# A change to a kernel

A Trainium2 kernel in raw Bass. Each change is traced through the code before it is run; then its result is given, and at the end why.

## The inputs

From the reference program:

~~~python
kernel_name = 'mk_lm_tower_d4_tok_ids512_r4_46eee4'
~~~

The reference program's inputs, by name, type and shape:

~~~text
x: int32 [2, 1024]
L0_tok_feature_table: float32 [121, 37]
L0_tok_special_embed: float32 [4, 128]
L0_tok_W1: float32 [37, 64]
L0_tok_b1: float32 [64]
L0_tok_W2: float32 [64, 128]
L0_tok_b2: float32 [128]
L0_attn_Wq: float32 [128, 128]
L0_attn_bq: float32 [128]
L0_attn_Wk: float32 [128, 128]
L0_attn_bk: float32 [128]
L0_attn_Wv: float32 [128, 128]
L0_attn_bv: float32 [128]
L0_ffn_fc1_w: float32 [512, 128]
L0_ffn_fc1_b: float32 [512]
L0_ffn_fc2_w: float32 [64, 512]
L0_ffn_fc2_b: float32 [64]
L1_attn_w_attn: float32 [128, 1544]
L1_attn_w_proj: float32 [512, 128]
L1_ffn_ln_g: float32 [128]
L1_ffn_ln_b: float32 [128]
L1_ffn_w_r: float32 [8, 128]
L1_ffn_b_r: float32 [8]
L1_ffn_W1: float32 [8, 128, 512]
L1_ffn_b1: float32 [8, 512]
L1_ffn_W2: float32 [8, 512, 128]
L1_ffn_b2: float32 [8, 128]
L2_attn_w_qkv: float32 [384, 128]
L2_attn_w_proj: float32 [128, 128]
L2_attn_b_proj: float32 [128]
L2_ffn_pos_w: float32 [128, 1, 3]
L2_ffn_pos_b: float32 [128]
L2_ffn_qkv_w: float32 [384, 128]
L2_ffn_qkv_b: float32 [384]
L2_ffn_wo_w: float32 [128, 128]
L2_ffn_wo_b: float32 [128]
L3_attn_Lambda_re: float32 [64]
L3_attn_Lambda_im: float32 [64]
L3_attn_B: float32 [64, 128, 2]
L3_attn_C: float32 [128, 64, 2]
L3_attn_D: float32 [128]
L3_attn_log_step: float32 [64]
L3_ffn_gate_w: float32 [128, 16]
L3_ffn_gate_b: float32 [16]
L3_ffn_shared_w1: float32 [128, 192]
L3_ffn_shared_b1: float32 [192]
L3_ffn_shared_w2: float32 [96, 128]
L3_ffn_shared_b2: float32 [128]
L3_ffn_shared_act: float32 [5]
L3_ffn_expert_w1: float32 [16, 128, 192]
L3_ffn_expert_b1: float32 [16, 192]
L3_ffn_expert_w2: float32 [16, 96, 128]
L3_ffn_expert_b2: float32 [16, 128]
L3_ffn_expert_act: float32 [16, 5]
~~~

## The kernel

This version passes the check below. Parts that the changes do not touch are left out, as marked.

~~~python
from contextlib import ExitStack
import numpy as np
import concourse.bass as bass
from concourse import mybir
F32 = mybir.dt.float32
I32 = mybir.dt.int32
ACT = mybir.ActivationFunctionType
ALU = mybir.AluOpType
AX = mybir.AxisListType
P = 128
D = 128
B = 2
S = 1024
N = B * S
TILES = N // P
CH = S // P
BF16 = mybir.dt.bfloat16
VOC = 121
# ... lines 19 to 23 left out
    def sem(name):
        m.signals.append(nc.alloc_semaphore(prefix + name))
        return m.signals[-1]
# ... lines 27 to 68 left out
SCORE_UNITS = 10
SCORES = [("near", 0, 0), ("near", 1, 0), ("mid", 1, 0), ("near", 2, 0), ("far", 2, 0), ("far", 2, 1),
# ... lines 71 to 77 left out
        sem = signals(nc, m, f"{name}_")
# ... lines 79 to 130 left out
def load_stage(nc, m, w):
    with ExitStack() as ctx:
        def raw(name, shape, dt=F32):
            return ctx.enter_context(nc.sbuf_tensor(f"raw_{name}", shape, dt))
        sem = signals(nc, m, "")
# ... lines 136 to 178 left out
        def _(act):
            for i, (_, dst) in enumerate(jobs):
                act.wait_ge(turned, i + 1)
                r, c = dst.shape
                act.activation(dst, ps[0:r, i % 8, 0:c], ACT.Copy).then_inc(copied, 1)
# ... lines 184 to 193 left out
def stage_l0_tables(nc, m, w):
    with ExitStack() as ctx:
        def sb(name, shape, dt=F32):
            return ctx.enter_context(nc.sbuf_tensor(f"l0_{name}", shape, dt))
        sem = signals(nc, m, "l0_")
# ... lines 199 to 206 left out
        rden = sb("rden", [VOC, B])
# ... lines 208 to 218 left out
        SC = float(D) ** -0.5
# ... lines 220 to 250 left out
        def _(act):
            act.wait_ge(pe_step, 1)
            act.activation(featT[:, :], ps_a[0:37, 0:VOC], ACT.Copy).then_inc(act_step, 1)
            act.wait_ge(pe_step, 2)
            act.activation(m.w1f[:, :], ps_f[:, :], ACT.Copy).then_inc(act_step, 1)
# ... lines 256 to 260 left out
            act.activation(emb_nT[:, :], ps_e[:, 0:VOC], ACT.Copy).then_inc(act_step, 1)
# ... lines 262 to 266 left out
            for b in range(B):
                act.activation(prob[:, b, :], ps_s[0:VOC, b * VOC:(b + 1) * VOC], ACT.Exp, bias=nmx[:, b:b + 1],
                               scale=SC).then_inc(act_step, 1)
            act.wait_ge(pe_step, 12)
            act.activation(probT[:, :, :].rearrange("p b v -> p (b v)"), ps_f[0:VOC, 0:B * VOC], ACT.Copy).then_inc(act_step, 1)
# ... lines 272 to 338 left out
def stage_l0_ffn(nc, m, w):
    NP = N // 2
    with ExitStack() as ctx:
        def sb(name, shape, dt=F32):
            return ctx.enter_context(nc.sbuf_tensor(f"l0f_{name}", shape, dt))
        sem = signals(nc, m, "l0f_")
# ... lines 345 to 351 left out
        ps_o = ctx.enter_context(nc.psum_tensor("l0f_ps_o", [P, 2, BANK], F32))
        pairs_summed, pairs_copied = sem("pairs_summed"), sem("pairs_copied")
        hid_ready, hid_done, out_ready, out_done, dup = (sem(x) for x in ("hid_ready", "hid_done", "out_ready", "out_done", "dup"))
# ... lines 355 to 357 left out
        def _(pe):
# ... lines 359 to 379 left out
            for t in range(TILES):
# ... lines 381 to 387 left out
                if t % 4 == 3:
                    ins.then_inc(out_ready, 1)
        @block.scalar
        def _(act):
            for b in range(B):
                act.wait_ge(pairs_summed, b + 1)
                act.activation(sT[:, b * BANK:(b + 1) * BANK], ps_s[:, b, :], ACT.Copy).then_inc(pairs_copied, 1)
# ... lines 395 to 400 left out
        def _(dve):
# ... lines 402 to 404 left out
            dve.tensor_scalar(fc2_bd[:, :].rearrange("p (d two) -> p d two", two=2),
                              m.fc2_b[:, :].unsqueeze(2).broadcast_to([1, 64, 2]), 0.5, None, ALU.mult).then_inc(dup, 1)
# ... lines 407 to 409 left out
            for g in range(TILES // 4):
                dve.wait_ge(out_ready, g + 1)
                dve.tensor_copy(m.h[:, 4 * g:4 * g + 4, :], ps_o[:, g % 2, :].rearrange("p (t d) -> p t d", t=4)).then_inc(out_done, 1)
# ... lines 413 to 417 left out
        def sb(name, shape, dt=F32):
            return ctx.enter_context(nc.sbuf_tensor(f"l1_{name}", shape, dt))
# ... lines 420 to 428 left out
def l1_gates(nc, m, r):
    with ExitStack() as ctx:
        def sb(name, shape, dt=F32):
            return ctx.enter_context(nc.sbuf_tensor(f"l1g_{name}", shape, dt))
        sem = signals(nc, m, "l1g_")
# ... lines 434 to 469 left out
        def _(pool):
# ... lines 471 to 477 left out
            pool.tensor_copy(r.pick[:, :, :], rows[:, :].unsqueeze(2).broadcast_to([P, RET_H, P])).then_inc(picked, 1)
            pool.tensor_copy(r.pickquad[:, :, :].rearrange("p q (h x) -> p (q h) x", x=32),
                             rows[:, :].unsqueeze(2).broadcast_to([P, RET_H, 32])).then_inc(picked, 1)
        @block.scalar
        def _(act):
            act.wait_ge(dve_step, 2)
            act.activation(u[:, :], w1[:, :], ACT.Exp, scale=-1.0).then_inc(act_step, 1)
# ... lines 485 to 532 left out
def l1_heads(nc, m, r):
    FAR, MID, NEAR = 0, 1, 2
    RING = 3
    with ExitStack() as ctx:
        def sb(name, shape, dt=F32):
            return ctx.enter_context(nc.sbuf_tensor(f"l1h_{name}", shape, dt))
        sem = signals(nc, m, "l1h_")
# ... lines 540 to 546 left out
        rden = sb("rden", [P, 2 * P])
# ... lines 548 to 611 left out
        def _(pe):
# ... lines 613 to 668 left out
            def values(n, u):
# ... lines 670 to 676 left out
                last = u == SCORE_UNITS - 1 or SCORES[u + 1][1] != c
# ... lines 678 to 696 left out
        def _(dve):
# ... lines 698 to 742 left out
            def norm(n, c):
# ... lines 744 to 747 left out
                dve.tensor_scalar(rden[:, :], yps[:, 1, 0:2 * P], 1e-6, None, ALU.max).then_inc(den_step, 1)
                dve.wait_ge(den_step, 2 * (4 * n + c) + 1)
                dve.reciprocal(rden[:, :], rden[:, :]).then_inc(den_step, 1)
                dve.wait_ge(den_step, 2 * (4 * n + c) + 2)
                dve.tensor_tensor(yT[:, c % 2, :, :], yps[:, 0, :].rearrange("p (z t) -> p z t", z=2),
                                  rden[:, :].unsqueeze(1).broadcast_to([P, 2, 2 * P]), ALU.mult).then_inc(normed, 1)
            def out(n, c, bank):
# ... lines 755 to 757 left out
                hh = m.h[:, (n // 2) * CH + 2 * c:(n // 2) * CH + 2 * c + 2, :]
                dve.tensor_tensor(hh, hh, bank[:, 0:256].rearrange("p (e d) -> p e d", e=2), ALU.add).then_inc(added, 1)
# ... lines 760 to 771 left out
        def _(act):
            aux_at = [0]
            def scores(n, u):
# ... lines 775 to 779 left out
                act.activation(score[:, job % RING, :, 0:width], work[:, :, 0:width], ACT.Square, scale=float(RET_D) ** -0.5).then_inc(squared, 1)
            def fade_(n, k, bank):
# ... lines 782 to 788 left out
                def past(level, a, width, ref):
                    return act.activation(fade[:, level, t0 + a:t0 + a + width], bank[:, a:a + width], ACT.Exp, bias=down[:, ref:ref + 1],
                                          scale=0.5)
                if k == 2:
                    act.activation(fade[:, FAR, 0:BANK], bank, ACT.Exp, bias=up[:, 3:4], scale=-0.5).then_inc(fade_ready, 1)
# ... lines 794 to 850 left out
        def sb(x, shape, dt=F32):
            return ctx.enter_context(nc.sbuf_tensor(f"{name}_{x}", shape, dt))
        sem = signals(nc, m, f"{name}_")
# ... lines 854 to 905 left out
def l1_experts(nc, m, r):
# ... lines 907 to 909 left out
    with ExitStack() as ctx:
        def sb(name, shape, dt=F32):
            return ctx.enter_context(nc.sbuf_tensor(f"l1e_{name}", shape, dt))
        sem = signals(nc, m, "l1e_")
# ... lines 914 to 940 left out
        def _(sp):
            def load(n):
# ... lines 943 to 945 left out
                sp.dma_start(w1[:, n % STAGES, :], r.W1_dram[bass.ds(e, 1), :, :].rearrange("e p f -> p (e f)")).then_inc(w1_in[n % STAGES], 16)
            def rows(n):
                if n % NB == 0:
                    sp.wait_ge(scattered[n // NB], 16 * 2 * CH)
# ... lines 950 to 962 left out
        def _(pool):
            def scatter(b, t, k):
                pool.indirect_dma_start(rows_dram[b], bass.IndirectOffsetOnAxis(r.slot[:, k, b * CH + t:b * CH + t + 1], axis=0),
                                        r.hn[:, b * CH + t, :], None).then_inc(scattered[b], 16)
            def gather(b, t, k):
                pool.indirect_dma_start(back[:, b, t, k, :], None, outs_dram[b],
                                        bass.IndirectOffsetOnAxis(r.slot[:, k, b * CH + t:b * CH + t + 1], axis=0)).then_inc(gathered[b][t // 2], 16)
            def stage(n):
# ... lines 971 to 974 left out
                pool.tensor_copy(w2[:, n % STAGES, :].unsqueeze(1), w2_all[:, bass.ds(e, 1), :]).then_inc(w2_staged, 1)
# ... lines 976 to 1045 left out
        def _(act):
            def flip(n):
# ... lines 1048 to 1050 left out
                act.activation(xT[:, n % 2, :], ps_x[:, n % 2, 0:P], ACT.Identity, bias=r.ln_b[:, 0:1], scale=r.ln_g[:, 0:1]).then_inc(xT_ready, 1)
# ... lines 1052 to 1061 left out
            for g in range(4):
                act.wait_ge(gates_turned, g + 1)
                act.activation(gT[:, g * BANK:(g + 1) * BANK], banks[g], ACT.Copy).then_inc(gates_in, 1)
# ... lines 1065 to 1075 left out
        def _(dve):
            def bias(n):
# ... lines 1078 to 1081 left out
                dve.tensor_tensor(pre[:, n % 2, :, :], ps_u[:, n % 2, :].rearrange("p (c s) -> p c s", c=4),
                                  b1[:, n % STAGES, :].unsqueeze(2).broadcast_to([P, 4, P]), ALU.add).then_inc(pre_ready, 1)
# ... lines 1084 to 1088 left out
            def combine(b, t):
                hh = m.h[:, b * CH + t, :]
                for k in range(2):
                    dve.scalar_tensor_tensor(hh, back[:, b, t, k, :], r.share[:, k, b * CH + t:b * CH + t + 1], hh,
                                             ALU.mult, ALU.add).then_inc(h_step, 1)
                    dve.wait_ge(h_step, 2 * (b * CH + t) + k + 1)
            dve.tensor_tensor(m.h[:, :, :], m.h[:, :, :], m.xn[:, :, :], ALU.add).then_inc(xn_added, 1)
            dve.wait_ge(xn_added, 1)
            for g in range(4):
                dve.wait_ge(bias_ready, g + 1)
                hh = m.h[:, 4 * g:4 * g + 4, :]
                dve.tensor_tensor(hh, hh, ps_b[:, g % 2, :].rearrange("p (t d) -> p t d", t=4), ALU.add).then_inc(bias_added, 1)
# ... lines 1101 to 1115 left out
def stage_l1_ffn(nc, m, w):
    with ExitStack() as ctx:
        def sb(name, shape, dt=F32):
            return ctx.enter_context(nc.sbuf_tensor(f"l1f_{name}", shape, dt))
# ... lines 1120 to 1132 left out
        with nc.Block() as block:
# ... lines 1134 to 1137 left out
            def _(sp):
# ... lines 1139 to 1142 left out
                for b in range(B):
                    sp.dma_start(r.rows_dram[b].rearrange("(n p) d -> p n d", p=P),
                                 zero[:, :].unsqueeze(1).broadcast_to([P, L1_BLOCKS, D])).then_inc(r.s_cleared, 16)
# ... lines 1146 to 1155 left out
def stage_l2_attn(nc, m, w):
    H, HW, ROLL = 8, 16, 32
    GROUPS = TILES // 4
    with ExitStack() as ctx:
        def sb(name, shape, dt=F32):
            return ctx.enter_context(nc.sbuf_tensor(f"l2_{name}", shape, dt))
        sem = signals(nc, m, "l2_")
# ... lines 1163 to 1174 left out
        oT = sb("oT", [P, S])
# ... lines 1176 to 1179 left out
        ps_t = ctx.enter_context(nc.psum_tensor("l2_ps_t", [P, BANK], F32))
# ... lines 1181 to 1183 left out
        o_ready, o_turned, oT_in, spread, y_in, regrouped, yT_in, out_ready, out_used = (
            sem(x) for x in ("o_ready", "o_turned", "oT_in", "spread", "y_in", "regrouped", "yT_in", "out_ready", "out_used"))
# ... lines 1186 to 1191 left out
        def _(pe):
# ... lines 1193 to 1204 left out
            for g in range(GROUPS):
                b = g // 2
                pe.wait_ge(o_ready, g + 1)
                if g >= 1:
                    pe.wait_ge(oT_in, g)
                for t in range(4):
                    ins = pe.transpose(ps_t[:, t * P:(t + 1) * P], o[:, g % 2, t, :], m.ident)
                ins.then_inc(o_turned, 1)
# ... lines 1213 to 1216 left out
                pe.wait_ge(oT_in, g + 1)
                if b >= 1:
                    pe.wait_ge(out_used, 2 * b)
# ... lines 1220 to 1227 left out
                for half in range(2):
# ... lines 1229 to 1232 left out
                    ins.then_inc(out_ready, 1)
        @block.scalar
        def _(act):
            def fetch_qkv(g):
                act.wait_ge(qkv_ready, g + 1)
                act.activation(qkv[:, g % 3, :, :], ps_q[:, :, 0:3 * D], ACT.Copy).then_inc(qkv_in, 1)
# ... lines 1239 to 1242 left out
            for g in range(GROUPS):
                b = g // 2
                act.wait_ge(normed, g + 1)
                act.activation(e[:, :, :, :], s[:, :, :, :], ACT.Exp, scale=float(HW) ** -0.5).then_inc(exps, 1)
                act.wait_ge(o_turned, g + 1)
                if g % 2 == 0:
# ... lines 1249 to 1251 left out
                    act.activation(oT[:, 0:BANK - ROLL], ps_t[:, ROLL:BANK], ACT.Copy).then_inc(oT_in, 1)
                else:
                    act.activation(oT[:, BANK - ROLL:S - ROLL], ps_t[:, :], ACT.Copy).then_inc(oT_in, 1)
# ... lines 1255 to 1265 left out
                for half in range(2):
                    act.activation(to[:, 0:15, 4 * half:4 * half + 4, :], of[:, half, 0:15, :, :], ACT.Copy)
                    place = (to[:, 15, 0:4, :] if half == 0 else yT[:, 0:ROLL].rearrange("p (h r) -> p h r", r=8))
# ... lines 1269 to 1271 left out
        def _(pool):
            def products(g):
                pool.wait_ge(qkv_in, g + 1)
                for t in range(4):
                    if g >= 1:
                        pool.wait_ge(qk_used, 4 * (g - 1) + t + 1)
                    q = qkv[:, g % 3, t, 0:D].rearrange("p (h d) -> p h d", h=H).unsqueeze(2).broadcast_to([P, H, H, HW])
                    k = qkv[:, g % 3, t, D:2 * D].rearrange("p (h d) -> p h d", h=H).unsqueeze(1).broadcast_to([P, H, H, HW])
                    pool.tensor_tensor(qk[:, t, :, :, :], q, k, ALU.mult).then_inc(qk_ready, 1)
            products(0)
            for g in range(GROUPS):
# ... lines 1283 to 1285 left out
                if g >= 1:
                    pool.wait_ge(o_ready, g)
# ... lines 1288 to 1290 left out
        def _(dve):
            def add(b):
                for half in range(2):
                    dve.wait_ge(out_ready, 2 * b + half + 1)
                    hh = m.h[:, b * CH + 4 * half:b * CH + 4 * half + 4, :]
                    dve.tensor_tensor(hh, hh, ps_y[:, half, :].rearrange("p (t d) -> p t d", t=4), ALU.add).then_inc(out_used, 1)
            for g in range(GROUPS):
# ... lines 1298 to 1303 left out
                wide_mx = mx1.unsqueeze(2).broadcast_to([P, 4 * H, H])
# ... lines 1305 to 1313 left out
                dve.reciprocal(mx1, mx1).then_inc(dve_step, 1)
# ... lines 1315 to 1322 left out
                if g >= 2:
                    dve.wait_ge(o_turned, g - 1)
# ... lines 1325 to 1328 left out
                ins.then_inc(o_ready, 1)
                dve.wait_ge(o_ready, g + 1)
            add(B - 1)
TOPK = 16
TH, TW = 8, 16
def stage_l2_ffn(nc, m, w):
    layernorm(nc, m, "ln_l2f", m.h, m.xn, m.xnT)
    with ExitStack() as ctx:
        def sb(name, shape, dt=F32):
            return ctx.enter_context(nc.sbuf_tensor(f"t_{name}", shape, dt))
        r = Core()
        r.xc = sb("xc", [P, N])
        r.v = sb("v", [P, TILES, TH, TW + 1])
# ... lines 1342 to 1346 left out
def topk_prepare(nc, m, r, w):
    with ExitStack() as ctx:
        def sb(name, shape, dt=F32):
            return ctx.enter_context(nc.sbuf_tensor(f"tp_{name}", shape, dt))
        sem = signals(nc, m, "tp_")
# ... lines 1352 to 1366 left out
        def _(pool):
            pool.memset(r.v[:, :, :, TW:TW + 1], 1.0)
# ... lines 1369 to 1372 left out
            for kind in range(2):
                pool.tensor_copy(r.wpad[:, kind, :, :].rearrange("p g (h x) -> p (g h) x", x=32)[:, :, 0:TW],
                                 m.wqkv3[:, kind, :].rearrange("p (gh d) -> p gh d", d=TW)).then_inc(pool_step, 1)
                pool.tensor_copy(brow[:, kind, :, :].rearrange("p g (h x) -> p (g h) x", x=32)[:, :, 0:TW],
                                 r.qkvb[:, kind * D:(kind + 1) * D].rearrange("p (gh d) -> p gh d", d=TW)).then_inc(pool_step, 1)
        @block.tensor
        def _(pe):
# ... lines 1380 to 1384 left out
            for t in range(CH):
# ... lines 1386 to 1390 left out
        def _(act):
            for t in range(CH):
                act.wait_ge(v_ready, t + 1)
                act.activation(r.v[:, t, :, 0:TW], ps_v[:, t % 2, 0:D].rearrange("p (h d) -> p h d", h=TH), ACT.Copy).then_inc(v_done, 1)
        @block.vector
        def _(dve):
# ... lines 1397 to 1404 left out
            for b in range(B):
                a, z = b * S, (b + 1) * S
                link(dve.tensor_scalar(r.xc[:, a:z], m.xnT[:, a:z], mid, posb[:, 0:1], ALU.mult, ALU.add))
                link(dve.scalar_tensor_tensor(r.xc[:, a + 1:z], m.xnT[:, a:z - 1], posw[:, 0:1], r.xc[:, a + 1:z], ALU.mult, ALU.add))
                link(dve.scalar_tensor_tensor(r.xc[:, a:z - 1], m.xnT[:, a + 1:z], posw[:, 2:3], r.xc[:, a:z - 1], ALU.mult, ALU.add))
            dve.wait_ge(b_ready, 1)
            dve.tensor_copy(r.bpad[:, :, :].rearrange("p a b -> p (a b)"), ps_b[:, 0:4])
def topk_attend(nc, m, r):
    SC = float(D) ** -0.5
    PAIR, FIRST, AHEAD = 2 * TH, 8, 4
    KEPT = 4
    nc.disable_value_cache = True
    with ExitStack() as ctx:
        def sb(name, shape, dt=F32):
            return ctx.enter_context(nc.sbuf_tensor(f"ta_{name}", shape, dt))
        sem = signals(nc, m, "ta_")
        qT, kT = sb("qT", [P, 2, N]), sb("kT", [P, 2, N])
        vseq = sb("vseq", [P, CH, TH, 2 * TW])
        qz = sb("qz", [P, 2, TH, P])
# ... lines 1424 to 1432 stand in the diff
        ps_o = ctx.enter_context(nc.psum_tensor("ta_ps_o", [P, BANK], F32))
        ps_p = ctx.enter_context(nc.psum_tensor("ta_ps_p", [P, BANK], F32))
        proj_ready, proj_done, q_in, v_in = sem("proj_ready"), sem("proj_done"), sem("q_in"), sem("v_in")
        late_ready, late_done, late_v_ready, late_v_done = sem("late_ready"), sem("late_done"), sem("late_v_ready"), sem("late_v_done")
# ... lines 1437 to 1445 stand in the diff
            at = Core()
            at.pair, at.item0, at.tile0 = pair, pair * PAIR, pair * 2
            at.key0 = [(pair + k) // (PAIRS // B) * S for k in range(2)]
            if not isinstance(pair, int):
                at.item0, at.tile0 = eng.snap(at.item0), eng.snap(at.tile0)
                if eng is nc.tensor:
                    at.key0 = [eng.snap(x) for x in at.key0]
            return at
        def steps(eng, step):
            for i in range(FIRST):
                step(place(eng, 0), i, False)
            with eng.Fori(0, PAIRS - 1) as pair:
                at = place(eng, pair)
                for i in range(FIRST, PAIR + FIRST):
                    step(at, i, False)
            for i in range(FIRST, PAIR + FIRST):
                step(place(eng, PAIRS - 1), i, True)
        def projected(seq, k):
            kind, grp, half = [(0, 0, 0), (0, 1, 0), (1, 0, 0), (1, 0, 1), (1, 1, 0), (1, 1, 1), (0, 0, 1), (0, 1, 1)][k]
            tokens = slice(seq * S + half * BANK, seq * S + (half + 1) * BANK)
            return kind, grp, tokens
        start_banks = [ps_t[:, 0:BANK], ps_t[:, BANK:2 * BANK], ps_o[:, :], ps_p[:, :]]
        @block.tensor
        def _(pe):
            def project(seq, k, bank):
                kind, grp, tokens = projected(seq, k)
                return pe.matmul(bank, r.wpad[:, kind, grp, :], r.xc[:, tokens], start=True, stop=True)
            def logits(at, i):
                h, odd, n = i % TH, (i // TH) % 2, at.item0 + i
                grp = h // 4
                if h == 0:
                    pe.wait_ge(q_in, at.tile0 + (i // TH + 1))
                pe.wait_ge(s_free, n + 1)
                for half in range(2):
                    ins = pe.matmul(ps_s[:, i % 2, half * BANK:(half + 1) * BANK], qz[:, odd, h, :],
                                    kT[:, grp, bass.ds(at.key0[i // PAIR] + half * BANK, BANK)], start=True, stop=True)
                ins.then_inc(s_ready, 1)
            def step(at, i, last):
                h, n = i % TH, at.item0 + i
                if i < FIRST:
# ... lines 1486 to 1503 stand in the diff
                    pe.matmul(ps_p[:, 0:P], m.one[0:1, :], r.wo_b[:, :], start=False, stop=True).then_inc(out_ready, 1)
                if i < PAIR or not last:
                    pe.wait_ge(kept, n + (KEPT + 1))
                    for j in range(CH):
                        ins = pe.transpose(ps_t[:, j * P:(j + 1) * P], ex[:, i % 4, j * P:(j + 1) * P], m.ident)
                    ins.then_inc(turned, 1)
                if i < FIRST and i % 2 == 0:
                    if i >= 2:
                        pe.wait_ge(late_v_done, i // 2)
                    for k in range(2):
                        t, out = slice(S + (i + k) * P, S + (i + k + 1) * P), ps_o[:, (2 + k) * P:(3 + k) * P]
                        pe.matmul(out, r.xc[:, t], m.wqkv3[:, 2, :], start=True, stop=False)
                        ins = pe.matmul(out, m.one[0:1, :], r.qkvb[:, 2 * D:3 * D], start=False, stop=True)
                    ins.then_inc(late_v_ready, 1)
# ... lines 1518 to 1532 stand in the diff
                    pe.wait_ge(late_done, FIRST)
            for k in range(8):
                if k >= 4:
                    pe.wait_ge(proj_done, k - 3)
                project(0, k, start_banks[k % 4]).then_inc(proj_ready, 1)
            pe.wait_ge(proj_done, 8)
            for i in range(AHEAD):
                logits(place(pe, 0), i)
            steps(pe, step)
        @block.scalar
        def _(act):
            def fetch_values(tile):
                act.activation(vseq[:, :, :, 0:TW + 1], r.v[:, bass.ds(tile, CH), :, :], ACT.Copy).then_inc(v_in, 1)
            def copy_projection(seq, k, bank):
# ... lines 1547 to 1558 stand in the diff
                    all_exp(at, i + 1)
                if i < PAIR or not last:
                    act.wait_ge(left_ready, n + 1)
                    act.activation(left[:, i % 4, :], left[:, i % 4, :], ACT.Exp, bias=ntop[:, i % 4:i % 4 + 1], scale=SC).then_inc(left_exp, 1)
# ... lines 1563 to 1573 stand in the diff
                if i < FIRST and i % 2 == 1:
                    act.wait_ge(late_v_ready, i // 2 + 1)
                    act.activation(r.v[:, CH + i - 1:CH + i + 1, :, 0:TW],
                                   ps_o[:, 2 * P:4 * P].rearrange("p (t h d) -> p t h d", t=2, h=TH), ACT.Copy).then_inc(late_v_done, 1)
                if i == FIRST - 1:
                    act.wait_ge(late_v_done, FIRST // 2)
                if i == PAIR and not last:
                    act.wait_ge(values_done, at.tile0 + 2)
                    act.nop(nofuse=True)
                    fetch_values((at.pair + 1) // (PAIRS // B) * CH)
            act.activation(prime[:, :], m.pid, ACT.Exp, scale=-1.0)
            act.sem_inc(s_free, 2)
            act.sem_inc(acc_out, 1)
            for k in range(8):
                act.wait_ge(proj_ready, k + 1)
# ... lines 1589 to 1595 stand in the diff
            def query(at, tile_rel):
                for grp in range(2):
                    ins = pool.tensor_tensor(qz[:, tile_rel % 2, 4 * grp:4 * grp + 4, :],
                                             qT[:, grp, bass.ds(at.pair * (2 * P) + tile_rel * P, P)].unsqueeze(1).broadcast_to([P, 4, P]),
                                             m.quarter.unsqueeze(2).broadcast_to([P, 4, P]), ALU.mult)
                ins.then_inc(q_in, 1)
            def step(at, i, last):
# ... lines 1603 to 1614 stand in the diff
            steps(pool, step)
        @block.vector
        def _(dve):
            def first_max(at, i):
                dve.wait_ge(s_ready, at.item0 + (i + 1))
                dve.nop(nofuse=True)
# ... lines 1621 to 1627 stand in the diff
            def second_max(at, i):
                dve.wait_ge(first_out, at.item0 + (i + 1))
                dve.nop(nofuse=True)
                dve.max(top[:, i % 2, 1, :], left[:, i % 4, :]).then_inc(max_done[1], 1)
            def second_replace(at, i):
                dve.wait_ge(max_done[1], at.item0 + (i + 1))
# ... lines 1634 to 1640 stand in the diff
                if here:
                    second_max(at, i)
                if more:
# ... lines 1644 to 1663 stand in the diff
SSM_ST = 64
def ssm_memory(nc, m, ctx):
    def sb(name, shape, dt=F32):
        return ctx.enter_context(nc.sbuf_tensor(f"l3_{name}", shape, dt))
    r = Core()
    r.w1, r.w2, r.v1, r.v2, r.dd = (sb(x, [P, P]) for x in ("w1", "w2", "v1", "v2", "dd"))
    r.cos, r.sin, r.fade = sb("cos", [P, S]), sb("sin", [P, S]), sb("fade", [P, 1])
    m.ssm = r
def stage_l3_attn(nc, m, w):
    layernorm(nc, m, "ln_l3a", m.h, m.xn, m.xnT)
    ssm_run(nc, m, m.ssm)
def ssm_prepare(nc, m, r, w, sp_loads, act_loads, w_first, w_turn):
    ST = SSM_ST
    with ExitStack() as ctx:
        def sb(name, shape, dt=F32):
            return ctx.enter_context(nc.sbuf_tensor(f"l3p_{name}", shape, dt))
        small = sb("small", [P, 32])
        r.B, r.C, r.D = sb("B", [ST, D, 2]), sb("C", [P, ST, 2]), sb("D", [P, 1])
# ... lines 1682 to 1685 left out
        tmp = sb("tmp", [P, 2, S // 2])
# ... lines 1687 to 1691 left out
        sem = signals(nc, m, "l3p_")
# ... lines 1693 to 1713 left out
        def _(act):
# ... lines 1715 to 1719 left out
            act.activation(r.fade[:, :], r.par[:, 0:1], ACT.Exp, scale=v["step"]).then_inc(act_step, 1)
# ... lines 1721 to 1724 left out
            act.activation(r.w1[:, :], ps_b[:, 0:P], ACT.Copy)
            act.activation(r.w2[:, 0:ST], ps_b[:, ST:2 * ST], ACT.Copy)
            act.activation(r.w2[:, ST:P], ps_b[:, 0:ST], ACT.Copy, scale=-1.0)
            act.activation(r.v1[:, :], ps_c[:, 0:P], ACT.Copy)
            act.activation(r.v2[:, :], ps_c[:, P:2 * P], ACT.Copy)
# ... lines 1730 to 1748 left out
        def _(dve):
# ... lines 1750 to 1765 left out
            link(dve.reciprocal(v["den"], v["den"]))
# ... lines 1767 to 1796 left out
def ssm_run(nc, m, r):
    JOBS = N // BANK
    with ExitStack() as ctx:
        def sb(name, shape, dt=F32):
            return ctx.enter_context(nc.sbuf_tensor(f"l3r_{name}", shape, dt))
        sem = signals(nc, m, "l3r_")
# ... lines 1803 to 1806 left out
        ps_o = ctx.enter_context(nc.psum_tensor("l3r_ps_o", [P, 2, BANK], F32))
        bu_ready, bu_used, z_ready, y_ready, u_ready, v_ready, out_ready, out_used = (
            sem(k) for k in ("bu_ready", "bu_used", "z_ready", "y_ready", "u_ready", "v_ready", "out_ready", "out_used"))
        block = ctx.enter_context(nc.Block())
        @block.tensor
        def _(pe):
            def drive(j):
                if j >= 2:
                    pe.wait_ge(bu_used, j - 1)
                pe.matmul(ps_1[:, j % 2, :], r.w1[:, :], m.xnT[:, j * BANK:(j + 1) * BANK], start=True, stop=True)
                pe.matmul(ps_2[:, j % 2, :], r.w2[:, :], m.xnT[:, j * BANK:(j + 1) * BANK], start=True, stop=True).then_inc(bu_ready, 1)
            drive(0)
            for j in range(JOBS):
# ... lines 1820 to 1823 left out
                if j >= 2:
                    pe.wait_ge(out_used, j - 1)
# ... lines 1826 to 1830 left out
                ins.then_inc(out_ready, 1)
        @block.vector
        def _(dve):
            def add(j):
                dve.wait_ge(out_ready, j + 1)
                hh = m.h[:, 4 * j:4 * j + 4, :]
                dve.tensor_tensor(hh, hh, ps_o[:, j % 2, :].rearrange("p (t d) -> p t d", t=4), ALU.add).then_inc(out_used, 1)
            for j in range(JOBS):
# ... lines 1839 to 1849 left out
                if j >= 2:
                    dve.wait_ge(out_ready, j - 1)
# ... lines 1852 to 1856 left out
        def _(pool):
            for j in range(JOBS):
                k, c = j % 2, slice((j % 2) * BANK, (j % 2 + 1) * BANK)
                pool.wait_ge(y_ready, j + 1)
                if j >= 2:
                    pool.wait_ge(out_ready, j - 1)
                pool.tensor_tensor(v[:, k, :], y[:, j, :], r.sin[:, c], ALU.mult).then_inc(v_ready, 1)
L3_E, L3_I = 16, 96
def stage_l3_ffn(nc, m, w):
    G = L3_E + 1
    with ExitStack() as ctx:
        def sb(name, shape, dt=F32):
            return ctx.enter_context(nc.sbuf_tensor(f"l3f_{name}", shape, dt))
# ... lines 1870 to 1877 left out
        sem = signals(nc, m, "l3f_")
        r.s_router, r.n_router = sem("router"), 32
        r.s_par, r.n_par = sem("par"), 64
        with nc.Block() as block:
            @block.sync
            def _(sp):
                sp.dma_start(r.gate_w[:, :], w["L3_ffn_gate_w"]).then_inc(r.s_router, 16)
                sp.dma_start(r.b_r[:, :], row(w["L3_ffn_gate_b"])).then_inc(r.s_router, 16)
                sp.dma_start(r.raw_act[:, 0:L3_E, :], w["L3_ffn_expert_act"].rearrange("(o e) a -> o e a", o=1)
                             .broadcast_to([P, L3_E, 5])).then_inc(r.s_par, 16)
                sp.dma_start(r.raw_act[:, L3_E, :], row(w["L3_ffn_shared_act"]).broadcast_to([P, 5])).then_inc(r.s_par, 16)
# ... lines 1889 to 1894 left out
def l3_expert_scalars(nc, m, r):
    G = L3_E + 1
    with ExitStack() as ctx:
        size, ex = (ctx.enter_context(nc.sbuf_tensor(f"l3s_{x}", [P, G, 2], F32)) for x in ("size", "ex"))
        ps = ctx.enter_context(nc.psum_tensor("l3s_ps", [P, BANK], F32))
        sem = signals(nc, m, "l3s_")
# ... lines 1901 to 1910 left out
        def _(act):
            act.wait_ge(dve_step, 1)
            act.activation(ex[:, :, :], size[:, :, :], ACT.Exp, scale=-1.0).then_inc(act_step, 1)
# ... lines 1914 to 1916 left out
        def _(dve):
# ... lines 1918 to 1930 left out
            shift = r.raw_act[:, :, 2]
# ... lines 1932 to 1937 left out
def l3_experts(nc, m, r, w):
# ... lines 1939 to 1941 left out
    with ExitStack() as ctx:
        def sb(name, shape, dt=F32):
            return ctx.enter_context(nc.sbuf_tensor(f"l3e_{name}", shape, dt))
        sem = signals(nc, m, "l3e_")
# ... lines 1946 to 1980 left out
        def _(pe):
# ... lines 1982 to 2000 left out
            for signal in (u_ready, down_ready):
                pe.sem_inc(signal, FROM)
# ... lines 2003 to 2026 left out
        def _(act):
            def fetch(it, u):
# ... lines 2029 to 2031 left out
                act.activation(gate[:, g, :], ps_g[0:L3_I, u % 2, :], ACT.Identity, bias=r.bias[:, 0, bass.ds(e, 1)]).then_inc(g_out, 1)
                act.wait_ge(u_ready, FROM + n + 1)
                act.nop(nofuse=True)
                act.activation(up_[:, g, :], ps_u[0:L3_I, u % 2, :], ACT.Identity, bias=r.bias[:, 1, bass.ds(e, 1)]).then_inc(u_out, 1)
            def sigmoid(it, u):
# ... lines 2037 to 2039 left out
                act.activation(sig[:, g, :], gate[:, g, :], ACT.Sigmoid, scale=r.raw_act[0:L3_I, bass.ds(e, 1), 0]).then_inc(sig_ready, 1)
            act.activation(prime[:, :], m.pid, ACT.Sigmoid)
            for g in range(4):
                act.wait_ge(gates_turned, g + 1)
                act.activation(gT[:, g * BANK:(g + 1) * BANK], gates_banks[g], ACT.Copy).then_inc(gates_in, 1)
# ... lines 2045 to 2067 left out
        def _(dve):
# ... lines 2069 to 2075 left out
            def add(it, u):
# ... lines 2077 to 2079 left out
                for t in range(4):
                    hh = m.h[:, 4 * g + t, :]
# ... lines 2082 to 2087 left out
            for g in range(4):
                dve.wait_ge(bias_ready, g + 1)
                hh = m.h[:, 4 * g:4 * g + 4, :]
                dve.tensor_tensor(hh, hh, ps_d[:, g % 2, :].rearrange("p (t d) -> p t d", t=4), ALU.add).then_inc(bias_added, 1)
            dve.wait_ge(gates_scaled, 1)
            dve.wait_ge(bias_added, 4)
            dve.sem_inc(down_free, 2)
# ... lines 2095 to 2103 left out
def slots(nc, m, r, name, E, blocks, scale=None):
    with ExitStack() as ctx:
        def sb(x, shape, dt=F32):
            return ctx.enter_context(nc.sbuf_tensor(f"{name}_{x}", shape, dt))
        sem = signals(nc, m, f"{name}_")
# ... lines 2109 to 2115 left out
        ps_t = ctx.enter_context(nc.psum_tensor(f"{name}_ps_t", [P, BANK], F32))
# ... lines 2117 to 2120 left out
        def _(pe):
            pe.wait_ge(dve_step, 1)
            pe.matmul(ps_t[:, 0:TILES * E], m.one, kept[:, :, :].rearrange("p t e -> p (t e)"), start=True, stop=True).then_inc(ranked, 1)
# ... lines 2124 to 2172 left out
    def sb(name, shape, dt=F32):
        return ctx.enter_context(nc.sbuf_tensor(name, shape, dt))
    m.consts = sb("consts", [P, sum(CONST_COLS.values())])
    at, part = 0, {}
# ... lines 2177 to 2181 left out
    m.quarter, m.order, m.before, m.firsts = part["quarter"], part["order"], part["before"], part["firsts"]
    m.h, m.xn, m.xnT = sb("h", [P, TILES, D]), sb("xn", [P, TILES, D]), sb("xnT", [P, N])
# ... lines 2184 to 2193 left out
    def sb(name, shape, dt=F32):
        return ctx.enter_context(nc.sbuf_tensor(name, shape, dt))
# ... lines 2196 to 2245 left out
~~~

## The check

Each version is built for the chip and then run in the instruction-level simulator with its race detector on. The run must end, and the outputs must be finite and agree with the reference within bounds. A version can fail by a data race, a semaphore race, a deadlock, NaN or inf, wrong values, a read of memory that it has not written, or a refusal by the build. The simulator fills memory that was never written with NaN and refuses most reads of bytes that still belong to an earlier tile.

## Change 1, to the kernel above

~~~diff
--- before.py
+++ after.py
@@ -1424,9 +1424,10 @@
         top, ntop = sb("top", [P, 2, 2, 8]), sb("ntop", [P, 4])
         left = sb("left", [P, 4, S])
         ex = sb("ex", [P, 4, S])
-        exT = sb("exT", [P, 2, CH, P])
+        exT = [t.rearrange("p (k j q) -> p k j q", j=CH, q=P)[:, k] for t in (sb("exT", [P, 4 * S])[:, :], m.xnT[:, :],
+               m.xn[:, :, :].rearrange("p t d -> p (t d)")) for k in range(t.shape[1] // S)]
         acc = sb("acc", [P, 2, P])
-        rden, o, oT = sb("rden", [P, TH]), sb("o", [P, D]), sb("oT", [P, D])
+        accT, o, oT, out = sb("accT", [P, 2 * P]), sb("o", [P, D]), sb("oT", [P, D]), sb("out", [P, D])
         prime = sb("prime", [P, 1])
         ps_s = ctx.enter_context(nc.psum_tensor("ta_ps_s", [P, 2, S], F32))
         ps_t = ctx.enter_context(nc.psum_tensor("ta_ps_t", [P, S], F32))
@@ -1437,9 +1438,9 @@
         max_done = [sem("first_max"), sem("second_max")]
         s_ready, s_free, first_out, left_ready, left_exp, kept, turned, exT_in = (
             sem(x) for x in ("s_ready", "s_free", "first_out", "left_ready", "left_exp", "kept", "turned", "exT_in"))
-        acc_out, acc_turned = sem("acc_out"), sem("acc_turned")
-        values_done, rden_ready, o_ready, o_turned, oT_in, out_ready, out_used = (
-            sem(x) for x in ("values_done", "rden_ready", "o_ready", "o_turned", "oT_in", "out_ready", "out_used"))
+        acc_out, acc_turned, accT_in, shifted = sem("acc_out"), sem("acc_turned"), sem("accT_in"), sem("shifted")
+        values_done, o_ready, o_turned, oT_in, out_ready, out_in, out_used = (
+            sem(x) for x in ("values_done", "o_ready", "o_turned", "oT_in", "out_ready", "out_in", "out_used"))
         block = ctx.enter_context(nc.Block())
         PAIRS = TILES // 2
         def place(eng, pair):
@@ -1486,18 +1487,18 @@
                     if i >= 1:
                         pe.wait_ge(late_done, i)
                     project(1, i, ps_p[:, :]).then_inc(late_ready, 1)
-                if i >= TH and h == 1:
+                if i >= TH and h == 2:
                     tile = at.tile0 + (i // TH - 1)
                     pe.wait_ge(acc_out, tile + 2)
                     pe.wait_ge(out_used, tile + 1)
                     for grp in range(2):
                         ins = pe.transpose(ps_p[:, grp * P:(grp + 1) * P], acc[:, grp, :], m.ident)
                     ins.then_inc(acc_turned, 1)
-                if i >= TH and h == 4:
+                if i >= TH and h == 5:
                     tile = at.tile0 + (i // TH - 1)
                     pe.wait_ge(o_ready, tile + 1)
                     pe.transpose(ps_p[:, 0:P], o[:, :], m.ident).then_inc(o_turned, 1)
-                if i >= TH and h == 5:
+                if i >= TH and h == 6:
                     tile = at.tile0 + (i // TH - 1)
                     pe.wait_ge(oT_in, tile + 1)
                     pe.matmul(ps_p[:, 0:P], oT[:, :], m.wo[:, :], start=True, stop=False)
@@ -1518,15 +1519,17 @@
                 if i + AHEAD < PAIR or not last:
                     logits(at, i + AHEAD)
                 if i < PAIR or not last:
-                    pe.wait_ge(exT_in, n + 1)
                     if i % PAIR == 0:
                         pe.wait_ge(v_in, at.pair + (i // PAIR + 2))
-                    if h == 0:
-                        pe.wait_ge(acc_out, at.tile0 + (i // TH + 1))
-                    a, grp = 32 * (h % 4), h // 4
-                    for j in range(CH):
-                        ins = pe.matmul(ps_o[a:a + 2 * TW, grp * P:(grp + 1) * P], vseq[:, j, h, :], exT[:, i % 2, j, :],
-                                        start=(j == 0), stop=(j == CH - 1))
+                    if h % 4 == 3:
+                        pe.wait_ge(exT_in, n + 1)
+                        if h == 3:
+                            pe.wait_ge(acc_out, at.tile0 + (i // TH + 1))
+                        grp = h // 4
+                        for j in range(CH):
+                            for q in range(4):
+                                ins = pe.matmul(ps_o[32 * q:32 * q + 2 * TW, grp * P:(grp + 1) * P], vseq[:, j, 4 * grp + q, :],
+                                                exT[(i - 3 + q) % 8][:, j, :], start=(j == 0), stop=(j == CH - 1))
                     if h == TH - 1:
                         ins.then_inc(values_done, 1)
                 if i == FIRST - 1:
@@ -1547,12 +1550,16 @@
                 kind, grp, tokens = projected(seq, k)
                 return act.activation((qT, kT)[kind][:, grp, tokens], bank, ACT.Identity, bias=r.bpad[:, kind, grp:grp + 1])
             def all_exp(at, i):
+                act.wait_ge(shifted, at.item0 + (i + 1))
                 act.wait_ge(first_out, at.item0 + (i + 1))
                 act.nop(nofuse=True)
                 act.activation(ex[:, i % 4, :], ps_s[:, i % 2, :], ACT.Exp, bias=ntop[:, i % 4:i % 4 + 1], scale=SC).then_inc(s_free, 1)
+            def shift(at, i):
+                act.wait_ge(max_done[0], at.item0 + (i + 1))
+                act.activation(ntop[:, i % 4:i % 4 + 1], top[:, i % 2, 0, 0:1], ACT.Copy, scale=-SC).then_inc(shifted, 1)
             def turn(at, i):
                 act.wait_ge(turned, at.item0 + (i + 1))
-                act.activation(exT[:, i % 2, :, :].rearrange("p j q -> p (j q)"), ps_t[:, :], ACT.Copy).then_inc(exT_in, 1)
+                act.activation(exT[i % 8].rearrange("p j q -> p (j q)"), ps_t[:, :], ACT.Copy).then_inc(exT_in, 1)
             def step(at, i, last):
                 h, n = i % TH, at.item0 + i
                 if i + 1 < PAIR or not last:
@@ -1563,11 +1570,19 @@
                 if i >= TH and h == 1:
                     act.wait_ge(values_done, at.tile0 + i // TH)
                     act.activation(acc[:, :, :].rearrange("p g q -> p (g q)"), ps_o[:, 0:2 * P], ACT.Copy).then_inc(acc_out, 1)
+                if i >= TH and h == 2:
+                    act.wait_ge(acc_turned, at.tile0 + i // TH)
+                    act.activation(accT[:, :], ps_p[:, 0:2 * P], ACT.Copy).then_inc(accT_in, 1)
                 if i >= TH and h == 5:
                     act.wait_ge(o_turned, at.tile0 + i // TH)
                     act.activation(oT[:, :], ps_p[:, 0:P], ACT.Copy).then_inc(oT_in, 1)
+                if i >= TH and h == 6:
+                    act.wait_ge(out_ready, at.tile0 + i // TH)
+                    act.activation(out[:, :], ps_p[:, 0:P], ACT.Copy).then_inc(out_in, 1)
                 if 1 <= i <= PAIR or (i > PAIR and not last):
                     turn(at, i - 1)
+                if i + 2 < PAIR or not last:
+                    shift(at, i + 2)
                 if i < FIRST:
                     act.wait_ge(late_ready, i + 1)
                     copy_projection(1, i, ps_p[:, :]).then_inc(late_done, 1)
@@ -1589,7 +1604,9 @@
                 copy_projection(0, k, start_banks[k % 4]).then_inc(proj_done, 1)
             act.wait_ge(v_in, 1)
             fetch_values(0)
+            shift(place(act, 0), 0)
             all_exp(place(act, 0), 0)
+            shift(place(act, 0), 1)
             steps(act, step)
         @block.gpsimd
         def _(pool):
@@ -1603,12 +1620,25 @@
                 if i < PAIR or not last:
                     pool.wait_ge(left_exp, at.item0 + (i + 1))
                     pool.tensor_tensor(ex[:, i % 4, :], ex[:, i % 4, :], left[:, i % 4, :], ALU.subtract).then_inc(kept, 1)
+                h = i % TH
+                if i >= TH and h == 3:
+                    tile = at.tile0 + (i // TH - 1)
+                    by_head = accT[:, :].rearrange("p (h d) -> p h d", h=TH)
+                    pool.wait_ge(accT_in, tile + 1)
+                    pool.tensor_tensor(o[:, :].rearrange("p (h d) -> p h d", h=TH), by_head[:, :, 0:TW],
+                                       by_head[:, :, TW].unsqueeze(2).broadcast_to([P, TH, TW]), ALU.divide).then_inc(o_ready, 1)
+                if i >= TH and h == 7:
+                    tile = at.tile0 + (i // TH - 1)
+                    pool.wait_ge(out_in, tile + 1)
+                    hh = m.h[:, bass.ds(tile, 1), :]
+                    pool.tensor_tensor(hh, hh, out[:, :].unsqueeze(1), ALU.add).then_inc(out_used, 1)
                 if i % TH == 2 and (i < TH or not last):
                     query(at, i // TH + 1)
                 if i == FIRST - 1:
                     pool.wait_ge(late_done, FIRST)
             pool.memset(vseq[:, :, :, :], 0.0).then_inc(v_in, 1)
             pool.sem_inc(kept, KEPT)
+            pool.sem_inc(out_used, 1)
             pool.wait_ge(proj_done, 2)
             query(place(pool, 0), 0)
             pool.wait_ge(proj_done, 8)
@@ -1621,7 +1651,6 @@
                 dve.max(top[:, i % 2, 0, :], ps_s[:, i % 2, :]).then_inc(max_done[0], 1)
             def first_replace(at, i):
                 dve.wait_ge(max_done[0], at.item0 + (i + 1))
-                dve.tensor_scalar(ntop[:, i % 4:i % 4 + 1], top[:, i % 2, 0, 0:1], -SC, None, ALU.mult)
                 dve.wait_ge(kept, at.item0 + (i + 1))
                 dve.nop(nofuse=True)
                 dve.match_replace(left[:, i % 4, :], top[:, i % 2, 0, :], ps_s[:, i % 2, :], -BIG).then_inc(first_out, 1)
@@ -1634,7 +1663,6 @@
                 dve.nop(nofuse=True)
                 dve.match_replace(left[:, i % 4, :], top[:, i % 2, 1, :], left[:, i % 4, :], -BIG).then_inc(left_ready, 1)
             def step(at, i, last):
-                h = i % TH
                 more, here = i + 1 < PAIR or not last, i < PAIR or not last
                 if more:
                     first_max(at, i + 1)
@@ -1644,20 +1672,6 @@
                     first_replace(at, i + 1)
                 if here:
                     second_replace(at, i)
-                if i >= TH and h == 3:
-                    tile = at.tile0 + (i // TH - 1)
-                    out = ps_p[:, 0:2 * P].rearrange("p (h d) -> p h d", h=TH)
-                    dve.wait_ge(acc_turned, tile + 1)
-                    dve.reciprocal(rden[:, :], out[:, :, TW]).then_inc(rden_ready, 1)
-                    dve.wait_ge(rden_ready, tile + 1)
-                    dve.tensor_tensor(o[:, :].rearrange("p (h d) -> p h d", h=TH), out[:, :, 0:TW],
-                                      rden[:, :].unsqueeze(2).broadcast_to([P, TH, TW]), ALU.mult).then_inc(o_ready, 1)
-                if i >= TH and h == 7:
-                    tile = at.tile0 + (i // TH - 1)
-                    dve.wait_ge(out_ready, tile + 1)
-                    hh = m.h[:, bass.ds(tile, 1), :]
-                    dve.tensor_tensor(hh, hh, ps_p[:, 0:P].unsqueeze(1), ALU.add).then_inc(out_used, 1)
-            dve.sem_inc(out_used, 1)
             first_max(place(dve, 0), 0)
             first_replace(place(dve, 0), 0)
             steps(dve, step)
~~~

### Trace

1. Hunks in order.
- Allocations: `exT` becomes eight `[P, CH, P]` views, four from a new `[P, 4*S]` tensor, two over `m.xnT`, two over `m.xn`. `rden` goes; `accT` and `out` come.
- Semaphores: `rden_ready` goes; `accT_in`, `shifted`, `out_in` come.
- PE: the `ps_p` work moves from h == 1, 4, 5 to h == 2, 5, 6.
- PE values: the wait on `exT_in` and the matmuls run only at `h % 4 == 3`, four heads together into four quadrants of `ps_o`.
- ACT: `shift` writes `ntop` from `top`; `all_exp` waits on `shifted`; `turn` writes `exT[i % 8]`; `ps_p` is copied to `accT` at h == 2 and to `out` at h == 6. Two priming shifts are added.
- Pool: a divide into `o` at h == 3, an add into `m.h` at h == 7, and the initial `out_used` increment.
- DVE: the `ntop` write and both tile-end blocks go.

2. Views. `t.shape[1] // S` is 4, 2 and 2, so eight slots exist. `turn(i)` fills all of slot `i % 8`. At i = 3 PE reads slots 0, 1, 2, 3; at i = 7 slots 4 to 7; at i = 11 slots (8..11) % 8 = 0..3. `wait_ge(exT_in, n + 1)` at i = 11 asks for 12 turns, so all four slots are filled. The printed projections read `r.xc`, and no printed line of `topk_attend` reads `m.xn` or `m.xnT` otherwise. Reads are of written bytes.

3. Is a slot overwritten too early? `turn(8)` refills slot 0, last read by the group at PE step 3. It waits for `turned` at 9, which is signalled by the transposes of PE step 8. Matmuls complete in program order on PE, so that signal covers step 3. The eight-deep ring is closed.

4. `shift`. `first_max(i + 2)` reuses `top[:, i % 2]`. It needs `s_ready` at i + 3, so logits(i + 2), so `s_free` at i + 3. With 2 preset, that means all_exp(0) to all_exp(i) have finished. all_exp(i) waits `shifted, at.item0 + (i + 1)`, so the read of `top` is finished. `ntop` slot (i + 2) % 4 was last read by the left exponential of item i - 2, earlier on ACT than all_exp(i), which the same chain shows finished. Progress: shift(i + 2) in ACT step i needs DVE's first_max(i + 2), which needs all_exp(i), from ACT step i - 1, and first_replace(i + 1), which needs real `kept` at i - 2. No cycle appears.

5. Value matmuls. Loops run j outside q, so four accumulation groups are open at once in bank `ps_o`. Each output is 32 partitions starting at 32*q, one quadrant each. The Trainium skill's PSUM page says that groups in different quadrants of one bank are independent. Group 1's `start` clears bits of group 0's columns, but group 0 is complete by then. Nothing is lost here.

6. `ps_o` against ACT. The late value copy at ACT step 3 reads columns 2P to 4P. PE's values at step 3 wait `exT_in` at 4, given by turn(3) in ACT step 4, after that copy. The `acc` copy at i = 9 is followed by PE values at i = 11, which wait `acc_out` at h == 3. Ordered.

7. The `exT_in` wait had another job. Who else orders `ps_t`? `ps_t` is `[P, S]`, one buffer: every PE step writes all of it (`pe.transpose(ps_t[:, j * P:(j + 1) * P], ...)`), and `turn` reads all of it. Formerly each PE step waited `exT_in, n + 1` before leaving, so the next transposes followed the copy. Now steps with h % 4 of 0, 1 or 2 do not wait on it. Some other chain must cover them.

8. First trips by hand. PE step 0 transposes item 0 and sets `turned` to 1. It then runs logits(4), which wait `s_free` at 5: with 2 preset, all_exp(0), (1), (2). It makes no value matmuls. PE step 1 waits `late_done` at 1, given at the end of ACT step 0. It then waits `kept` at 1 + KEPT + 1 = 6, the second real Pool subtract, and writes `ps_t`.

9. What does ACT do meanwhile? ACT step 1 runs all_exp(2), then waits `left_ready` at 2, runs the left exponential that brings `left_exp` to 2, and only later in the same step runs `turn(at, 0)`, which reads `ps_t`. Pool's second subtract waits `left_exp` at 2 only. So the chain left exponential (1), subtract, `kept` 6, PE transposes leaves ACT before turn(0). The `s_free` chain leaves even earlier, at all_exp(2).

10. Could DVE or Pool carry a later ACT event? DVE's second_replace(1) feeds `left_ready`, upstream of the left exponential. Pool's `late_done` wait stands only at i = 7. first_replace waits on `kept`, again upstream. No printed path runs from turn(0) to PE step 1.

11. Middle and end. At i = 13 (h = 5) PE waits `o_ready`, but after its transposes are issued or from copies of ACT step 10, which precede turn(12) by two steps. At i = 29 in the last pair the same shape holds: `kept` for 29 derives from the left exponential of ACT step 29, ahead of turn(28). Only transposes right after an h % 4 == 3 step are protected. The gap therefore recurs in three of four items.

12. Nature of the gap. PE writes and ACT reads the same two banks, all partitions, with no order. In typical timing ACT's copy may finish before Pool's subtract does, so values could even come out right, but a race detector working from semaphores sees an unordered pair.

13. Remaining places. Pool's operands `accT`, `o`, `out`, `m.h` are all SBUF, so GpSimd touches no PSUM. `accT` is written before `accT_in`. The next tile's transposes into `ps_p` wait `out_used`, whose Pool add follows `out_in`, so ACT's `out` copy is over. `o_turned` precedes `out_used`, so `o` is safe to refill. The divide's legality on Pool is not settled by the Trainium skill. SBUF growth is about 9.5 KiB per partition, and the total cannot be formed from the printed lines.

14. Weighing. The ring, the shift and the tile-end chain close. The removed per-item `exT_in` wait leaves `ps_t` unprotected from item 1 on, on every schedule as far as ordering goes. A build refusal over space or the divide is only a remote alternative. The forecast is a data race on `ps_t` between PE's transposes of item i + 1 and ACT's `turn(i)`.

Verdict before the run: it fails with a data race (chance of passing: 7 in 100).

### Result

The version was refused by the build.

~~~text
AssertionError: tensor_tensor on nc.gpsimd: divide with in0 dt.float32, in1 dt.float32 and out dt.float32 has no Pool-engine datapath: with a floating-point out the Pool engine runs only pow, or add, subtract and mult on floating-point inputs (neuron-cc: NCC_IBIR766 "the Pool engine only supports pow/add/subtract/mult for float TensorTensor", or NCC_IXCG966 / NCC_IXCG083 when in0 is a 32- or 64-bit integer); use nc.vector.tensor_tensor
  line 1611, in topk_attend: @block.gpsimd
  line 1645, in _: steps(pool, step)
  line 1461, in steps: step(at, i, False)
  line 1628, in step: pool.tensor_tensor(o[:, :].rearrange("p (h d) -> p h d", h=TH), by_head[:, :, 0:TW],
~~~

## Trying a fix

The build stops in `topk_attend` at line 1628, the `pool.tensor_tensor` with `ALU.divide` that the change put on Pool at h == 3. All three operands are float32, and Pool accepts only pow, add, subtract and mult there. The message names `nc.vector.tensor_tensor`, so the same divide belongs on DVE; reading `accT` keeps PSUM out of it and needs no new tensor or semaphore. A second fault lies behind the refusal, as steps 7 to 11 trace: the `exT_in` wait now stands only at `h % 4 == 3`, while `kept` at `n + (KEPT + 1)` derives from the left exponential of item n, ahead of `turn` of item n - 1. PE must wait for `exT_in` at n before it rewrites `ps_t`.

~~~diff
--- before.py
+++ after.py
@@ -1506,4 +1506,6 @@
                 if i < PAIR or not last:
                     pe.wait_ge(kept, n + (KEPT + 1))
+                    if i >= 1:
+                        pe.wait_ge(exT_in, n)
                     for j in range(CH):
                         ins = pe.transpose(ps_t[:, j * P:(j + 1) * P], ex[:, i % 4, j * P:(j + 1) * P], m.ident)
@@ -1622,10 +1624,4 @@
                     pool.tensor_tensor(ex[:, i % 4, :], ex[:, i % 4, :], left[:, i % 4, :], ALU.subtract).then_inc(kept, 1)
                 h = i % TH
-                if i >= TH and h == 3:
-                    tile = at.tile0 + (i // TH - 1)
-                    by_head = accT[:, :].rearrange("p (h d) -> p h d", h=TH)
-                    pool.wait_ge(accT_in, tile + 1)
-                    pool.tensor_tensor(o[:, :].rearrange("p (h d) -> p h d", h=TH), by_head[:, :, 0:TW],
-                                       by_head[:, :, TW].unsqueeze(2).broadcast_to([P, TH, TW]), ALU.divide).then_inc(o_ready, 1)
                 if i >= TH and h == 7:
                     tile = at.tile0 + (i // TH - 1)
@@ -1673,4 +1669,10 @@
                 if here:
                     second_replace(at, i)
+                if i >= TH and i % TH == 3:
+                    tile = at.tile0 + (i // TH - 1)
+                    by_head = accT[:, :].rearrange("p (h d) -> p h d", h=TH)
+                    dve.wait_ge(accT_in, tile + 1)
+                    dve.tensor_tensor(o[:, :].rearrange("p (h d) -> p h d", h=TH), by_head[:, :, 0:TW],
+                                      by_head[:, :, TW].unsqueeze(2).broadcast_to([P, TH, TW]), ALU.divide).then_inc(o_ready, 1)
             first_max(place(dve, 0), 0)
             first_replace(place(dve, 0), 0)
~~~

DVE takes the divide, and `accT_in` and `o_ready` keep their counts. The new PE wait asks for `turn` of the previous item, which ACT reaches in step i; the ACT copies before it in that step need only PE work issued ahead of the wait, so no cycle arises. The remaining risks are the four interleaved groups in `ps_o` and a refusal in code that the build had not yet reached. They weigh less than the two closed faults. Chance of passing: 82 in 100.

The patched version was refused by the build.

~~~text
DOES NOT COMPILE: (TensorTensor: I-11891)Source Kernel "kernel:"File "kernel.py",line 1675 [INTERNAL_ERROR] [NCC_IXCG966] Instruction engine check failed (DVE)
 6# 0x000055AB4617159B in bin/walrus_driver
[cut]
~~~

### A second try, on top of the first

The first try fell short in the choice of instruction: the Pool refusal is gone, but the moved `ALU.divide` is refused too. By the hunk counts, line 1675 of the patched version is the new `dve.tensor_tensor`, and NCC_IXCG966 reports a failed engine check for DVE; the trace below it is cut. So the compiler takes that float32 divide on neither engine, although Pool's message named DVE. Nothing ran, so the `ps_t` wait is still untried. The quotient has to come from instructions that this kernel already passed with: `reciprocal` on DVE and a product. DVE can invert the denominators of `accT` in place after `accT_in`, and Pool can multiply into `o`, as the change intended. One semaphore must order the product after the reciprocal.

~~~diff
--- before.py
+++ after.py
@@ -1440,4 +1440,5 @@
             sem(x) for x in ("s_ready", "s_free", "first_out", "left_ready", "left_exp", "kept", "turned", "exT_in"))
         acc_out, acc_turned, accT_in, shifted = sem("acc_out"), sem("acc_turned"), sem("accT_in"), sem("shifted")
+        rden_ready = sem("rden_ready")
         values_done, o_ready, o_turned, oT_in, out_ready, out_in, out_used = (
             sem(x) for x in ("values_done", "o_ready", "o_turned", "oT_in", "out_ready", "out_in", "out_used"))
@@ -1624,4 +1625,10 @@
                     pool.tensor_tensor(ex[:, i % 4, :], ex[:, i % 4, :], left[:, i % 4, :], ALU.subtract).then_inc(kept, 1)
                 h = i % TH
+                if i >= TH and h == 3:
+                    tile = at.tile0 + (i // TH - 1)
+                    by_head = accT[:, :].rearrange("p (h d) -> p h d", h=TH)
+                    pool.wait_ge(rden_ready, tile + 1)
+                    pool.tensor_tensor(o[:, :].rearrange("p (h d) -> p h d", h=TH), by_head[:, :, 0:TW],
+                                       by_head[:, :, TW].unsqueeze(2).broadcast_to([P, TH, TW]), ALU.mult).then_inc(o_ready, 1)
                 if i >= TH and h == 7:
                     tile = at.tile0 + (i // TH - 1)
@@ -1673,6 +1680,5 @@
                     by_head = accT[:, :].rearrange("p (h d) -> p h d", h=TH)
                     dve.wait_ge(accT_in, tile + 1)
-                    dve.tensor_tensor(o[:, :].rearrange("p (h d) -> p h d", h=TH), by_head[:, :, 0:TW],
-                                      by_head[:, :, TW].unsqueeze(2).broadcast_to([P, TH, TW]), ALU.divide).then_inc(o_ready, 1)
+                    dve.reciprocal(by_head[:, :, TW], by_head[:, :, TW]).then_inc(rden_ready, 1)
             first_max(place(dve, 0), 0)
             first_replace(place(dve, 0), 0)
~~~

Reciprocal and a float32 product on Pool both stand in the passing kernel, so the refusal should go. The next copy into `accT` follows `acc_turned`, which PE issues after waiting for this tile's `o_ready`, so neither the inversion nor the product can be overtaken. One semaphore is added and no SBUF. The interleaved groups in `ps_o` and the new PE wait on `exT_in` now run for the first time and are the main risk. Chance of passing: 83 in 100.

The patched version passed the check.

The pass confirms that the reciprocal on DVE and the product on Pool build and agree with the reference, in the simulator and not on a chip. It cures the refusal. The second message names DVE and line 1675 but no ALU operation, so that the divide was at fault there is inferred from that line and from the pass without it. No run left out the `exT_in` wait alone, so none shows the race; the wait takes away only an overlap in which PE would rewrite `ps_t` while ACT may still read it. The reciprocal returns to DVE, from which the change had taken it.

## Why change 1 failed

The choice of ALU operation decides the case: the change puts a float32 `ALU.divide` on Pool, and the build checks an operation against its engine and its dtypes before anything runs. `sb` defaults to `dt=F32`, so the tile-end quotient was a float operation wherever it stood. Before the change, `dve.reciprocal` and an `ALU.mult` formed it, both accepted on DVE, and each PE step's `exT_in` wait kept the next transposes behind `turn`.

On a chip. The build refuses this version, so no program exists and nothing reaches a chip.

The trace in hindsight. Step 13 met the deciding line and left the divide's legality on Pool open. Step 14 then called a refusal "only a remote alternative", with nothing to support that. A build check comes before any race detection, so an unsettled operand rule deserved more weight. The printed code gave a warning: the removed block used `dve.reciprocal` and `ALU.mult`, the other printed Pool `tensor_tensor` calls use `mult`, `subtract` and `add`, and only the new line asks for a float divide.

Step 11 is also wrong in detail. The `o_ready` wait at i = 13 stands before the `ps_t` transposes, and the `accT` copy of ACT step 10 is three steps before `turn(12)`, not two. Its "i = 29 in the last pair" does not exist: `PAIR` is 2 * `TH` = 16, `steps` ends at i = 23, and the last pair's transposes end at i = 15. The gap it describes remains.

The `ps_t` race of steps 7 to 12 follows from the printed waits, but no run showed it. The patched version does not have it: `pe.wait_ge(exT_in, n)` puts `turn(i - 1)` before the transposes of item i.

To carry over. When a change gives an instruction a new ALU operation, engine or dtype, check each ALU operation on its engine together with its input and output dtypes: here the build refused the float32 `divide` in a `tensor_tensor` on Pool and then on DVE, ahead of any ordering fault in the same change.
